# A change to a kernel

A Trainium2 kernel in raw Bass. Each change is traced through the code before it is run; then its result is given, and at the end why.

## The inputs

From the reference program:

~~~python
kernel_name = 'mk_seq_preln_d4_jaxref_r8_8fc7a2'
~~~

The reference program's inputs, by name, type and shape:

~~~text
L0_attn_x: float32 [4, 512, 128]
L0_attn_g1: float32 [128]
L0_attn_b1: float32 [128]
L0_attn_Wqkv_a: float32 [128, 384]
L0_attn_bqkv_a: float32 [384]
L0_attn_Wp_a: float32 [128, 128]
L0_attn_bp_a: float32 [128]
L0_attn_Wqkv_s: float32 [128, 384]
L0_attn_bqkv_s: float32 [384]
L0_attn_Wo_s: float32 [128, 128]
L0_attn_bo_s: float32 [128]
L0_attn_Wo: float32 [128, 128]
L0_attn_bo: float32 [128]
L0_attn_gm: float32 [128]
L0_attn_bm: float32 [128]
L0_attn_W1: float32 [128, 512]
L0_attn_b1m: float32 [512]
L0_attn_W2: float32 [512, 128]
L0_attn_b2m: float32 [128]
L0_ffn_gate_w: float32 [8, 128]
L0_ffn_experts_gate_up: float32 [8, 352, 128]
L0_ffn_experts_down: float32 [8, 128, 176]
L0_ffn_shared_gate_w: float32 [352, 128]
L0_ffn_shared_up_w: float32 [352, 128]
L0_ffn_shared_down_w: float32 [128, 352]
L0_ffn_shared_expert_gate_w: float32 [1, 128]
L1_attn_ln_g: float32 [128]
L1_attn_ln_b: float32 [128]
L1_attn_qkv_w: float32 [384, 128]
L1_attn_qkv_b: float32 [384]
L1_attn_gate_w: float32 [128, 128]
L1_attn_gate_b: float32 [128]
L1_attn_proj_w: float32 [128, 128]
L1_attn_proj_b: float32 [128]
L1_ffn_gate_w: float32 [16, 128]
L1_ffn_gate_bias: float32 [16]
L1_ffn_Wg: float32 [16, 64, 128]
L1_ffn_Wu: float32 [16, 64, 128]
L1_ffn_Wd: float32 [16, 128, 64]
L1_ffn_Ws_g: float32 [128, 128]
L1_ffn_Ws_u: float32 [128, 128]
L1_ffn_Ws_d: float32 [128, 128]
L2_attn_ln_w: float32 [128]
L2_attn_ln_b: float32 [128]
L2_attn_Wi: float32 [64, 128]
L2_attn_bi: float32 [64]
L2_attn_Wf: float32 [64, 128]
L2_attn_bf: float32 [64]
L2_attn_Wz: float32 [64, 128]
L2_attn_bz: float32 [64]
L2_attn_Wo: float32 [64, 128]
L2_attn_bo: float32 [64]
L2_attn_Wp: float32 [128, 64]
L2_attn_bp: float32 [128]
L2_ffn_W_fc: float32 [512, 128]
L2_ffn_W_proj: float32 [128, 512]
L3_attn_wq: float32 [128, 128]
L3_attn_bq: float32 [128]
L3_attn_wk: float32 [128, 128]
L3_attn_bk: float32 [128]
L3_attn_wv: float32 [128, 128]
L3_attn_bv: float32 [128]
L3_attn_wo: float32 [128, 128]
L3_attn_bo: float32 [128]
L3_ffn_router_w: float32 [128, 8]
L3_ffn_router_b: float32 [8]
L3_ffn_w1: float32 [8, 128, 512]
L3_ffn_b1: float32 [8, 512]
L3_ffn_gate: float32 [8, 512]
L3_ffn_w2: float32 [8, 512, 128]
L3_ffn_b2: float32 [8, 128]
L3_ffn_sw1: float32 [128, 256]
L3_ffn_sb1: float32 [256]
L3_ffn_sgate: float32 [256]
L3_ffn_sw2: float32 [256, 128]
L3_ffn_sb2: float32 [128]
L3_ffn_shared_weight: float32 []
L3_ffn_ln_g: float32 [128]
L3_ffn_ln_b: float32 [128]
~~~

## The kernel

This version passes the check below. Parts that the changes do not touch are left out, as marked.

~~~python
from contextlib import ExitStack
import numpy as np
import concourse.bass as bass
from concourse import mybir
F32 = mybir.dt.float32
BF16 = mybir.dt.bfloat16
ALU = mybir.AluOpType
ACT = mybir.ActivationFunctionType
AX = mybir.AxisListType
P = 128
B, L, D, H = 2, 512, 128, 16
E = D // H
NT = B * L // P
# ... lines 14 to 27 left out
MOE = {"L0": dict(blocks=14, experts=8, table=9, topk=2, glu=True),
       "L1": dict(blocks=9, experts=16, table=17, topk=4, glu=True),
       "L3": dict(blocks=34, experts=8, table=9, topk=2, glu=False)}
# ... lines 31 to 95 left out
def lay_out(x):
# ... lines 97 to 110 left out
    for n in ("g1", "b1", "gm", "bm", "bp_a", "bo_s"):
# ... lines 112 to 151 left out
    a.put("gate", np.concatenate([columns(P, g["L3_ffn_gate"].reshape(-1)), columns(P, g["L3_ffn_sgate"])], 1))
    a.put("b1", np.concatenate([columns(P, g["L3_ffn_b1"].reshape(-1)), columns(P, g["L3_ffn_sb1"])], 1))
# ... lines 154 to 169 left out
    gate = padded(np.concatenate([gu[:, :176].reshape(-1, D), g["L0_ffn_shared_gate_w"]], 0).T, n0)
# ... lines 171 to 173 left out
    streams["L0"] = (np.concatenate([blocks_in(gate), blocks_in(up)], 2).reshape(-1, 2 * P), down.T)
    gate = np.concatenate([g["L1_ffn_Wg"].reshape(-1, D), g["L1_ffn_Ws_g"]], 0).T
    up = np.concatenate([g["L1_ffn_Wu"].reshape(-1, D), g["L1_ffn_Ws_u"]], 0).T
    down = np.concatenate([g["L1_ffn_Wd"].transpose(1, 0, 2).reshape(D, -1), g["L1_ffn_Ws_d"]], 1)
    streams["L1"] = (np.concatenate([blocks_in(gate), blocks_in(up)], 2).reshape(-1, 2 * P), down.T)
# ... lines 179 to 196 left out
def unit_loop(eng, n, body):
# ... lines 198 to 200 left out
    with eng.Fori(1, last) as i:
# ... lines 202 to 205 left out
def program(nc, T, at, shapes, stop=99):
    with ExitStack() as ctx, ExitStack() as ctx_loop:
        def sb(name, shape, dt=F32):
            return ctx.enter_context(nc.sbuf_tensor(name, shape, dt))
        sems = {}
        def S(name):
            if name not in sems:
                sems[name] = phase["sems"].enter_context(nc.semaphore(name.replace(".", "_")))
            return sems[name]
        ONCE = {n: ctx.enter_context(nc.semaphore(n)) for n in
                ("x_first", "rows_in", "cf_in", "cb_in", "ones_in", "wall_L0", "wall_L1", "wall_L2", "wall_L3",
                 "column_zero", "zero_in", "v_ready", "half_ready", "stack_zero", "q_zero")}
        PS = ctx.enter_context(nc.psum_tensor("PS", [P, 8, 512], F32))
        X = sb("X", [P, NT, D])
        A = sb("A", [P, NT, D])
# ... lines 221 to 246 left out
        small = sb("small", [P, 8, NT])
# ... lines 248 to 254 left out
        b1g = sb("b1g", [P, 34, 2])
# ... lines 256 to 258 left out
        vec = sb("vec", [P, 4])
# ... lines 260 to 262 left out
        def w(layer, name, a=0, b=None):
            o, n, r = at[layer][name]
            return WALL[layer][0:r, o + a:o + (n if b is None else b)]
# ... lines 266 to 284 left out
        def flat(buf):
            return buf[:, :, :].rearrange("p t d -> p (t d)")
        with nc.Block() as once:
            @once.sync
            def _(sp):
                sp.dma_start(BIG[:, 3, :], T["x"][0:P, :]).then_inc(ONCE["x_first"], 16)
                sp.dma_start(WALL["L0"][:, :], T["wL0"]).then_inc(ONCE["wall_L0"], 16)
                sp.dma_start(ROWS[:, :], T["rows"]).then_inc(ONCE["rows_in"], 16)
                sp.dma_start(CF[:, :], T["cf"]).then_inc(ONCE["cf_in"], 16)
                sp.dma_start(CB[:, :], T["cb"]).then_inc(ONCE["cb_in"], 16)
                for n in ("L1", "L2", "L3"):
                    sp.dma_start(WALL[n][:, :], T["w" + n]).then_inc(ONCE["wall_" + n], 16)
                sp.wait_ge(ONCE["stack_zero"], 1)
                sp.dma_start(KS[M_ROW:M_ROW + 3, :, :].rearrange("p h t -> p (h t)"), T["ones_rows"]
                             ).then_inc(ONCE["ones_in"], 16)
            @once.vector
            def _(v):
                v.memset(QS[:, :, :].rearrange("p h t -> p (h t)").bitcast(F32), 0.0).then_inc(ONCE["q_zero"], 1)
            @once.scalar
            def _(act):
                act.wait_ge(ONCE["column_zero"], 1)
                k = KS[:, :, :].rearrange("p h t -> p (h t)").bitcast(F32)
                act.activation(k, small[:, 6, 0:1].to_broadcast([P, H * TOK // 2]), ACT.Copy
                               ).then_inc(ONCE["stack_zero"], 1)
            @once.gpsimd
            def _(g):
                g.memset(small[:, 6, :], 0.0).then_inc(ONCE["column_zero"], 1)
                g.memset(small[:, 7, :], -0.5).then_inc(ONCE["half_ready"], 1)
                g.memset(zero[:, :], 0.0).then_inc(ONCE["zero_in"], 1)
                g.memset(V[:, :, :, :], 0.0).then_inc(ONCE["v_ready"], 1)
                g.wait_ge(ONCE["v_ready"], 1)
                g.memset(V[:, :, :, E], 1.0).then_inc(ONCE["v_ready"], 1)
        NORMS = {
            "n0": (tok(BIG[:, 3, :]), True, [(A2, NTT, (w("L0", "g1"), w("L0", "b1")))]),
            "n0m": (tok(T0), False, [(tok(T1), T2, (w("L0", "gm"), w("L0", "bm")))]),
            "n0f": (X, False, [(A, AT, None)]),
            "n1": (X, True, [(A, AT, None), (A2, NTT, (w("L1", "ln_g"), w("L1", "ln_b")))]),
            "n1f": (X, False, [(A, AT, None)]),
            "n2": (X, True, [(A2, NTT, (w("L2", "ln_w"), w("L2", "ln_b")))]),
            "n2f": (X, False, [(A, AT, None)]),
            "n3": (X, False, [(A, NTT, None)]),
            "n3f": (X, False, [(A, AT, None)]),
# ... lines 327 to 331 left out
        def wait_norm(eng, k, n):
            eng.wait_ge(S("norm_in"), TURNED_AT[k] + n)
        def vector_norm(v, k, before=None):
# ... lines 335 to 343 left out
            def normed(dst, rstd, signal):
                for t in range(NT):
                    if t % TPB == 0:
                        v.wait_ge(S("norm_rstd"), 2 * NORM_AT[k] + t // TPB + 1)
                    v.tensor_scalar(dst[:, t, :], src[:, t, :], moments[:, t, 0:1], small[:, rstd, t:t + 1],
                                    ALU.subtract, ALU.mult).then_inc(S(k + signal), 1)
            if k == "n0":
                normed(A2, 5, "_second")
                normed(A, 1, "_first")
            else:
                if not second or len(turns) == 2:
                    normed(tok(T1) if k == "n0m" else A, 1, "_first")
                if second:
                    normed(A2, 5, "_second")
        def gpsimd_norm(g, k, chain):
            first = not NORMS[k][1] or k != "n2"
            for hf in range(2):
                ts = slice(TPB * hf, TPB * (hf + 1))
                g.wait_ge(S("norm_moments"), NT * NORM_AT[k] + TPB * (hf + 1))
                var = moments[:, ts, 1]
                if first:
                    chain(g.tensor_scalar(small[:, 0, ts], var, EPS, None, ALU.add))
                if NORMS[k][1]:
                    chain(g.tensor_scalar(small[:, 4, ts], var, 1.0 + EPS, EPS * EPS, ALU.mult, ALU.add))
                if first:
                    last = g.tensor_tensor(small[:, 1, ts], small[:, 0, ts], small[:, 7, ts], ALU.pow)
                if NORMS[k][1]:
                    last = g.tensor_tensor(small[:, 5, ts], small[:, 4, ts], small[:, 7, ts], ALU.pow)
                last.then_inc(S("norm_rstd"), 1)
        def tensor_norm(pe, k):
            for s, (src, _, affine) in enumerate(NORMS[k][2]):
                for hf in range(2):
                    pe.wait_ge(S(k + ("_second" if src is A2 else "_first")), TPB * (hf + 1))
# ... lines 377 to 382 stand in the diff
                    act.wait_ge(S("norm_turned"), TURNED_AT[k] + 2 * s + hf + 1)
                    if affine is None:
                        i = act.activation(dst[:, half(hf)], bank(2 * s + hf), ACT.Copy)
                    else:
                        i = act.activation(dst[:, half(hf)], bank(2 * s + hf), ACT.Identity,
                                           bias=affine[1], scale=affine[0])
                    i.then_inc(S("norm_in"), 1)
        LAYER = {"a": "L0", "s": "L0", "l": "L1", "f": "L3"}
        FROM = {"a": "n0", "s": "n0", "l": "n1", "f": "n3"}
        LINEAR = {"s": (SCALE, 1.0, 1e-4, 1e-6), "l": (None, None, 0.0, 1e-5)}
        def tensor_qkv(pe, a):
            lay = LAYER[a]
            pe.wait_ge(ONCE["wall_" + lay], 16)
            if a == "a":
                pe.wait_ge(ONCE["rows_in"], 16)
            if a == "s":
                pe.wait_ge(S("a.ot"), 2)
            if a == "l":
                for hf in range(2):
                    wait_norm(pe, "n1", hf + 1)
                    pe.matmul(bank(4 + hf), w(lay, "gate_w"), AT[:, half(hf)], start=True, stop=True
                              ).then_inc(S("l.gate"), 1)
            def heads(hf):
                wait_norm(pe, FROM[a], hf + (3 if a == "l" else 1))
                for i, m in enumerate(("_wq", "_wk")):
                    pe.matmul(bank(2 * i + hf), w(lay, a + m), NTT[:, half(hf)], start=True, stop=True
                              ).then_inc(S(a + ".qk"), 1)
            def gate_mean(hf):
                pe.wait_ge(S("l.gate_sig"), hf + 1)
                for t in range(TPB):
                    last = pe.matmul(PS[:, 6 + hf, t:t + 1], T2[:, tile(TPB * hf + t)], cf("ones"),
                                     start=(t == 0), stop=True, skip_group_check=True)
                last.then_inc(S("l.gate_mean"), 1)
            def gate_row(hf):
                pe.wait_ge(S("l.gate_inverse"), hf + 1)
                for t in range(TPB):
                    last = pe.transpose(PS[:, 6 + hf, tile(t)], GM[:, TPB * hf + t:TPB * hf + t + 1]
                                        .to_broadcast([P, P]), cf("ident"))
                last.then_inc(S("l.gate_row"), 1)
            def values_of(hf):
                pe.matmul(bank(4 + hf), row("ones"), row4(a + "_bv"), start=True, stop=True, skip_group_check=True)
                for t in range(TPB):
                    last = pe.matmul(PS[:, 4 + hf, tile(t)], NTT[:, tile(TPB * hf + t)], w(lay, a + "_wv"),
                                     start=False, stop=True, skip_group_check=True)
                last.then_inc(S(a + ".v"), 1)
# ... lines 428 to 436 stand in the diff
            else:
                for hf in range(2):
                    heads(hf)
                    values_of(hf)
        def vector_v(v, a, hf):
            v.wait_ge(S(a + ".v"), hf + 1)
            if a == "a":
                v.wait_ge(ONCE["v_ready"], 2)
            v.tensor_copy(V[:, TPB * hf:TPB * (hf + 1), :, 0:E],
                          bank(4 + hf).rearrange("p (t h e) -> p t h e", t=TPB, h=H)
                          ).then_inc(S(a + ".v_in"), 1)
        def scalar_qk(act, a):
            lay = LAYER[a]
            if a == "l":
                for hf in range(2):
                    act.wait_ge(S("l.gate"), hf + 1)
                    act.activation(T2[:, half(hf)], bank(4 + hf), ACT.Sigmoid, bias=w("L1", "gate_b")
                                   ).then_inc(S("l.gate_sig"), 1)
            for hf in range(2):
                for i, dst in enumerate((T0, T1)):
                    n, dst, e, src = 2 * hf + i, dst[:, half(hf)], (T2, T3)[i][:, half(hf)], bank(2 * i + hf)
                    bias = w(lay, a + ("_bq", "_bk")[i])
                    if a == "l":
                        act.wait_ge(S("l.z"), n + 1)
                        act.activation(e, dst, ACT.Exp).then_inc(S("l.e"), 1)
                        act.wait_ge(S("l.e"), n + 1)
                        act.activation(dst, dst, ACT.Relu).then_inc(S("l.relu"), 1)
                    elif a == "s":
                        act.wait_ge(S("s.qk"), n + 1)
                        if i == 0:
                            act.wait_ge(S("s.bias"), 1)
                            bias = vec[:, 2:3]
                        act.activation(e, src, ACT.Exp, bias=bias, scale=SCALE if i == 0 else 1.0
# ... lines 470 to 486 left out
        def vector_qk(v, a, link):
            lay = LAYER[a]
            if a == "s":
                v.tensor_scalar(vec[:, 2:3], w("L0", "s_bq"), SCALE, None, ALU.mult).then_inc(S("s.bias"), 1)
            for hf in range(2):
                hs, ts = half(hf), slice(TPB * hf, TPB * (hf + 1))
                if a == "l":
                    v.wait_ge(S("l.gate_mean"), hf + 1)
                    link(v.tensor_scalar(GM[:, ts], PS[:, 6 + hf, 0:TPB], EPS, None, ALU.add))
                    v.reciprocal(GM[:, ts], GM[:, ts]).then_inc(S("l.gate_inverse"), 1)
                    v.wait_ge(S("l.gate_row"), hf + 1)
                    link(v.tensor_tensor(T3[:, hs], bank(6 + hf), T2[:, hs], ALU.mult))
                    for i, (dst, bias) in enumerate(((T0, "_bq"), (T1, "_bk"))):
                        v.wait_ge(S("l.qk"), 2 * hf + i + 1)
                        v.scalar_tensor_tensor(out=dst[:, hs], in0=bank(2 * i + hf), scalar=w(lay, a + bias),
                                               in1=T3[:, hs], op0=ALU.add, op1=ALU.mult).then_inc(S("l.z"), 1)
                if a in LINEAR:
                    for i, dst in enumerate((T0, T1)):
                        e = (T2, T3)[i][:, hs]
                        if a == "s":
                            v.wait_ge(S("s.e"), 2 * hf + i + 1)
                            link(v.tensor_scalar(e, e, 1.0, LINEAR[a][2], ALU.min, ALU.add))
                        v.wait_ge(S(a + ".relu"), 2 * hf + i + 1)
                        v.scalar_tensor_tensor(out=dst[:, hs], in0=e, scalar=1.0 + LINEAR[a][2], in1=dst[:, hs],
                                               op0=ALU.min, op1=ALU.add).then_inc(S(a + ".f"), 1)
                    v.wait_ge(S(a + ".f"), 2 * hf + 2)
                for i, (src, left) in enumerate(((T0, T2), (T1, T3))):
                    v.wait_ge(S(a + ".p0"), 2 * hf + i + 1)
                    v.tensor_tensor(left[:, hs], src[:, hs], parts_of(i, 0)[:, hs], ALU.subtract
                                    ).then_inc(S(a + ".r"), 1)
                vector_v(v, a, hf)
                for i, left in enumerate((T2, T3)):
                    v.wait_ge(S(a + ".p1"), 2 * hf + i + 1)
                    v.tensor_tensor(parts_of(i, 2)[:, hs], left[:, hs], parts_of(i, 1)[:, hs], ALU.subtract
                                    ).then_inc(S(a + ".p2"), 1)
        STACK_DMAS = 16 * (len(Q_PARTS) + len(K_PARTS))
        def sync_stacks(sp, a):
            sp.wait_ge(ONCE["stack_zero"], 1)
            sp.wait_ge(ONCE["q_zero"], 1)
            for hf in range(2):
                for part in range(3):
                    for i, (dst, groups) in enumerate(((QS, Q_PARTS), (KS, K_PARTS))):
                        sp.wait_ge(S(a + f".p{part}"), 2 * hf + i + 1)
                        for g, p in enumerate(groups):
                            if p == part:
                                sp.dma_start(dst[E * g:E * (g + 1), :, half(hf)], parts_of(i, part)[:, half(hf)]
# ... lines 533 to 539 stand in the diff
            b = n % 3
            if n >= 3:
                pe.wait_ge(S(a + ".max"), n - 2)
            if a == "a":
                lo = 1 if G % TPB == 0 else 0
                for j in range(2):
                    h = 2 * u + j
                    last = pe.matmul(PS[:, b, 256 * j + 128 * lo:256 * (j + 1)], QS[0:STACK, h, tile(G)],
                                     KS[0:STACK, h, P * (G - 1 + lo):P * (G + 1)], start=True, stop=True,
                                     skip_group_check=True)
            else:
                bt, g = divmod(G, GROUPS)
                qt, j = divmod(u, 4)
                last = pe.matmul(bank(b), QS[0:STACK, 4 * g + j, tile(TPB * bt + qt)],
                                 KS[0:STACK, 4 * g + j, half(bt)], start=True, stop=True)
            last.then_inc(S(a + ".s1"), 1)
        def max_1(v, a, n):
            pl = plan(a)
            G, u = divmod(n, pl["units"])
            v.wait_ge(S(a + ".s1"), n + 1)
            if a == "a":
                lo = P if G % TPB == 0 else 0
                if n >= 2:
                    v.wait_ge(S(a + ".max"), n - 1)
                for j in range(2):
                    at = 512 * (n % 2) + 256 * j
                    last = v.tensor_tensor_reduce(out=AT[:, at + lo:at + 256],
                                                  in0=PS[:, n % 3, 256 * j + lo:256 * (j + 1)],
                                                  in1=cb("mask_q")[:, lo:256], scale=1.0, scalar=-3e38,
                                                  op0=ALU.add, op1=ALU.max,
                                                  accum_out=MX[:, G % 2, 2 * u + j:2 * u + j + 1])
                last.then_inc(S(a + ".max"), 1)
            else:
                v.tensor_reduce(MX[:, G % 2, u:u + 1], bank(n % 3), AX.X, ALU.max, negate=True
                                ).then_inc(S(a + ".max"), 1)
        def max_parts(v, a, G, link):
            pl = plan(a)
            v.wait_ge(S(a + ".max"), (G + 1) * pl["units"])
# ... lines 578 to 586 left out
            if a == "a":
                link(v.tensor_scalar(out[0], m, -1.0, None, ALU.mult))
                link(v.scalar_tensor_tensor(out=left, in0=m, scalar=-1.0, in1=out[0], op0=ALU.mult, op1=ALU.subtract))
# ... lines 590 to 622 left out
        def score_2(pe, a, n):
            pl = plan(a)
            G, u = divmod(n, pl["units"])
# ... lines 626 to 645 left out
        def exp_2(act, a, n):
            pl = plan(a)
            act.wait_ge(S(a + ".s2"), n + 1)
            if n >= 8:
                act.wait_ge(S(a + ".pv"), (n - 8) // pl["per"] + 1)
            act.activation(PR[:, n % 8, :], bank(3 + n % 3), ACT.Exp, scale=SCALE).then_inc(S(a + ".exp"), 1)
        def values(pe, a, i):
            pl = plan(a)
            per = pl["per"]
            G, k = divmod(i, pl["units"] // per)
            pe.wait_ge(S(a + ".exp"), (i + 1) * per)
# ... lines 657 to 660 left out
            if a == "a":
                first = G % TPB == 0
                for c in range(1 if first else 0, 2):
                    for j in range(4):
                        u = i * per + j // 2
# ... lines 666 to 669 left out
            else:
                bt, g = divmod(G, GROUPS)
                for j in range(4):
                    last = pe.matmul(PS[32 * j:32 * j + 32, 6, :], V[:, TPB * bt + k, 4 * g + j, :],
                                     PR[:, (i * per + j) % 8, :], start=(k == 0), stop=(k == 3),
                                     tile_position=(0, 32 * j))
            last.then_inc(S(a + ".pv"), 1)
        def copy_out(act, a, G):
            pl = plan(a)
            act.wait_ge(S(a + ".pv"), (G + 1) * (pl["units"] // pl["per"]))
# ... lines 680 to 690 left out
        def steps(a):
            pl = plan(a)
            n, u = 8 * pl["units"], pl["units"]
            for s in range(-pl["lead"], n):
                one = s + pl["lead"]
                turn = one // u - 1 if one % u == pl["turn"] and one >= u and one // u <= 8 else None
                yield s, (one if one < n else None), turn
        def tensor_softmax(pe, a):
# ... lines 699 to 701 left out
            pe.wait_ge(ONCE["ones_in"], 16)
            pe.wait_ge(ONCE["cb_in"], 16)
            for s, one, turn in steps(a):
                if one == 4 * pl["units"]:
# ... lines 706 to 708 left out
                if turn is not None:
                    turn_max(pe, a, turn)
                if s >= 0:
                    score_2(pe, a, s)
                    if s % pl["per"] == pl["per"] - 1 and s >= pl["per"]:
                        values(pe, a, s // pl["per"] - 1)
                if s == 7 * pl["units"] + 1:
                    tensor_gather(pe, a, 0)
            values(pe, a, 8 * pl["units"] // pl["per"] - 1)
            tensor_gather(pe, a, 1)
        def scalar_softmax(act, a):
            pl = plan(a)
            for s, _, turn in steps(a):
                if turn is not None:
                    copy_max(act, a, turn)
                if s >= 0:
                    exp_2(act, a, s)
                    if s % pl["units"] == pl["per"] + 1 and s >= pl["units"]:
                        copy_out(act, a, s // pl["units"] - 1)
            copy_out(act, a, 7)
        def vector_softmax(v, a, link):
            pl = plan(a)
            for n in range(8 * pl["units"]):
                max_1(v, a, n)
                if n % pl["units"] == pl["units"] - 1:
                    max_parts(v, a, n // pl["units"], link)
# ... lines 735 to 793 left out
        def vector_linear(v, a, link):
# ... lines 795 to 800 left out
            for n in range(NT):
                if n % TPB < TPB - 1:
# ... lines 803 to 805 left out
                    v.tensor_tensor(SM[:, (n + 1) % 2, :], bank(4), cf("block"), ALU.mult
                                    ).then_inc(S(a + ".state_in"), 1)
                for g in range(GROUPS):
# ... lines 809 to 812 left out
                    v.tensor_tensor(PR[:, i % 4, :].rearrange("p (j q) -> p j q", j=4),
                                    bank(i % 2).rearrange("p (j q) -> p j q", j=4), mask, ALU.mult
# ... lines 815 to 832 left out
        def tensor_gather(pe, a, hf):
# ... lines 834 to 837 left out
            else:
                pe.wait_ge(S(a + ".exp" if hf else a + ".max"), 8 * plan(a)["units"])
# ... lines 840 to 856 left out
        def vector_divide(v, a, hf):
            v.tensor_tensor(OT[:, half(hf)], bank(gather_banks(a, hf)[0]), T3[:, half(hf)], ALU.mult
# ... lines 859 to 874 left out
        def vector_back(v, name, dst, other, link, hf):
            v.wait_ge(S(name), hf + 1)
            ts = slice(TPB * hf, TPB * (hf + 1))
            link(v.tensor_tensor(dst[:, ts, :], bank(4 + hf).rearrange("p (t d) -> p t d", t=TPB),
                                 other[:, ts, :], ALU.add))
# ... lines 880 to 914 left out
        def tensor_experts(pe, m):
            c = MOE[m]
            units, t3, E1 = 2 * c["blocks"], 3 * c["table"], c["table"]
# ... lines 918 to 969 left out
            last4 = (units - 1) // 4
# ... lines 971 to 976 left out
            for u in range(4 * last4, units):
                if u + 1 < units:
# ... lines 979 to 996 left out
        def vector_experts(v, m, link):
            c = MOE[m]
            def unit(n, q):
# ... lines 1000 to 1004 left out
                v.tensor_tensor(PR[:, 4 + s, :], src, bank(2 * s + 1), ALU.mult).then_inc(S(m + ".gated"), 1)
                v.wait_ge(S(m + ".gated"), n + 1)
                v.tensor_tensor(HID(s), PR[:, 4 + s, :], bank((4, 7)[s]), ALU.mult).then_inc(S(m + ".hid"), 1)
# ... lines 1008 to 1011 left out
        def tensor_experts_3(pe):
            E1 = MOE["L3"]["table"]
            tensor_router(pe, "L3")
# ... lines 1015 to 1033 left out
            def expert(e, units=UNITS, more=True):
                for q in range(units):
                    if isinstance(e, int) and e * UNITS + q == 0:
                        pass
                    elif q + 1 < units:
# ... lines 1039 to 1052 left out
                    last = pe.matmul(PS[:, 4 + 3 * hf, tile(t)], C32[0:E1, tile(TPB * hf + t)], w("L3", "b2"),
                                     start=(t == 0), stop=True, skip_group_check=True)
# ... lines 1055 to 1059 left out
        def scalar_experts_3(act):
            E1 = MOE["L3"]["table"]
            act.wait_ge(S("L3.b1g"), 1)
            flat_b1g = b1g[:, :, :].rearrange("p b c -> p (b c)")
            def expert(e, first=0, units=UNITS):
                for q in range(first, units):
# ... lines 1066 to 1073 left out
                    act.activation(PR[:, q % 4, :], bank(q % 4), ACT.Gelu, bias=GB[:, q // 2, 0:1],
# ... lines 1075 to 1083 left out
        def vector_experts_3(v, link):
            def expert(e, done, before=None):
# ... lines 1086 to 1090 left out
                for hf in range(2):
                    v.wait_ge(S("L3.down"), done + hf)
                    for t in range(TPB):
                        to = T0[:, tile(TPB * hf + t)]
                        last = v.scalar_tensor_tensor(out=to, in0=PS[:, 6 - hf, tile(t)],
                                                      scalar=CE[:, TPB * hf + t:TPB * hf + t + 1],
                                                      in1=to, op0=ALU.mult, op1=ALU.add)
# ... lines 1098 to 1105 left out
        def rank_of(v, link, s, n, k, before, out, scratch, scratch2):
# ... lines 1107 to 1116 left out
            link(v.tensor_tensor(s2, s2, bf, ALU.mult))
            link(v.tensor_tensor(s1, s1, s2, ALU.add))
            link(v.tensor_reduce(out, s1, AX.X, ALU.add))
            link(v.tensor_scalar(out, out, float(k) - 0.5, None, ALU.is_lt))
        def top_of(v, link, s, n, k, out):
# ... lines 1122 to 1130 left out
            v.tensor_reduce(small[:, 3, :], above, AX.X, ALU.add)
            link(v.tensor_tensor_scan(T2[:, 384:384 + NT * n], cf(f"keep{n}"), T2[:, 256:256 + NT * n], 0.0,
                                      ALU.mult, ALU.add))
            link(v.tensor_tensor(nth, nth, small[:, 3, :].unsqueeze(2).to_broadcast([P, NT, n]), ALU.add))
            link(v.scalar_tensor_tensor(out=same, in0=nth, scalar=float(k), in1=same, op0=ALU.is_le, op1=ALU.mult))
            link(v.tensor_tensor(out, above, same, ALU.add))
        def bc(ap, n):
            return ap.unsqueeze(2).to_broadcast([P, NT, n])
        def vector_route(v, m, link):
# ... lines 1140 to 1145 left out
            r1 = small[:, 2, :]
# ... lines 1147 to 1149 left out
            if m == "L3":
                link(v.tensor_tensor(lg[:, :, 0:8], lp[:, :, 0:8],
                                     w("L3", "router3_b").unsqueeze(1).to_broadcast([P, NT, 8]), ALU.add))
            else:
                link(v.tensor_copy(lg[:, :, 0:NR], lp[:, :, 0:NR]))
            if m == "L1":
# ... lines 1156 to 1159 left out
                link(v.tensor_tensor(sfc, sc, w("L1", "router1_b").unsqueeze(1).to_broadcast([P, NT, 16]), ALU.add))
# ... lines 1161 to 1171 left out
                link(v.tensor_tensor(gs, best, second, ALU.add))
# ... lines 1173 to 1176 left out
                link(v.tensor_tensor(mk, g4, chosen, ALU.mult))
                low = T1[:, 448:480]
                link(v.tensor_scalar(low, T1[:, 288:320], -NEG, NEG, ALU.mult, ALU.add))
                link(v.tensor_tensor(mk, mk, low.unsqueeze(2).to_broadcast([P, 32, 4]), ALU.add))
                mt = T1[:, 320:448].rearrange("p (t e) -> p t e", t=NT)
                top_of(v, link, mt, 16, 4, sel)
                link(v.tensor_tensor(sel, sel, sc, ALU.mult))
                link(v.tensor_reduce(r1, sel, AX.X, ALU.add))
                link(v.tensor_scalar(r1, r1, 1e-20, None, ALU.add))
                link(v.reciprocal(r1, r1))
                link(v.tensor_tensor(sel, sel, bc(r1, 16), ALU.mult))
                link(v.tensor_scalar(CW[:, :, 0:16], sel, 2.5, None, ALU.mult))
                link(v.memset(CW[:, :, 16], 1.0))
            else:
                link(v.tensor_reduce(r1, lg[:, :, 0:8], AX.X, ALU.max))
                v.tensor_tensor(tmp, lg[:, :, 0:8], bc(r1, 8), ALU.subtract).then_inc(S(m + ".lg"), 1)
                v.wait_ge(S(m + ".sg"), 1)
                link(v.tensor_reduce(r1, sc, AX.X, ALU.add))
                link(v.reciprocal(r1, r1))
                link(v.tensor_tensor(sc, sc, bc(r1, 8), ALU.mult))
                top_of(v, link, sc, 8, 2, sel)
                if m == "L0":
                    link(v.tensor_tensor(CW[:, :, 0:8], sel, sc, ALU.mult))
                    v.wait_ge(S("L0.sw"), 1)
                    link(v.tensor_copy(CW[:, :, 8], small[:, 6, :]))
                else:
                    link(v.tensor_tensor(sel, sel, sc, ALU.mult))
                    link(v.tensor_reduce(r1, sel, AX.X, ALU.add))
                    link(v.reciprocal(r1, r1))
                    link(v.tensor_tensor(CW[:, :, 0:8], sel, bc(r1, 8), ALU.mult))
                    v.wait_ge(S("L3.sw"), 1)
                    v.tensor_copy(CW[:, :, 8], vec[:, 0:1].to_broadcast([P, NT])).then_inc(S("L3.cp"), 1)
                    v.wait_ge(S("L3.cp"), 1)
                    return
            n3 = 3 * E1
            cp = CPV(m).rearrange("p t (a e) -> p t a e", a=3)
            cw, left = CW[:, :, 0:E1], CWR[:, :, 0:E1]
            link(v.tensor_copy(cp[:, :, 0, :], cw))
            link(v.tensor_tensor(left, cw, cp[:, :, 0, :], ALU.subtract))
            link(v.tensor_copy(cp[:, :, 1, :], left))
            v.tensor_tensor(cp[:, :, 2, :], left, cp[:, :, 1, :], ALU.subtract).then_inc(S(m + ".cp"), 1)
        def scalar_route(act, m):
            c = MOE[m]
            n = c["experts"]
            act.wait_ge(S(m + ".lg"), 1)
            fn = ACT.Sigmoid if m == "L1" else ACT.Exp
            act.activation(T0[:, 256:256 + NT * n], T0[:, 768:768 + NT * n], fn).then_inc(S(m + ".sg"), 1)
            if m == "L0":
                act.activation(small[:, 6, :], T0[:, 0:NT * 32].rearrange("p (t e) -> p t e", t=NT)[:, :, 8],
                               ACT.Sigmoid).then_inc(S("L0.sw"), 1)
            if m == "L3":
                act.activation(vec[:, 0:1], w("L3", "shared_w"), ACT.Sigmoid).then_inc(S("L3.sw"), 1)
        def vector_add_experts(v, m, link, hf):
            v.wait_ge(S(m + ".down"), 2 * MOE[m]["blocks"] - 1 + hf)
# ... lines 1231 to 1240 stand in the diff
            phase["sems"], phase["block"] = ExitStack(), ExitStack()
            return phase["block"].enter_context(nc.Block())
        def end_phase():
            phase["block"].close()
            numbers = sorted(x.num for x in sems.values())
            assert numbers == list(range(numbers[0], numbers[0] + len(numbers)))
            nc.all_engine_barrier(sems_to_clear=range(numbers[0], numbers[-1] + 1))
            phase["sems"].close()
            sems.clear()
        def SPIKES(n):
            return PR[:, 6 + n % 2, :].bitcast(BF16)[:, HALF * (n // 2 % 2):HALF * (n // 2 % 2 + 1)]
        block = begin_phase()
        @block.sync
        def _(sp):
            sp.wait_ge(ONCE["x_first"], 16)
            sp.dma_start(flat(X), BIG[:, 3, :]).then_inc(S("x_in"), 16)
            sync_stacks(sp, "a")
            sync_max(sp, "a")
            sync_stacks(sp, "s")
            if stop > 1:
                sync_experts(sp, "L0")
            if stop > 2:
                sync_stacks(sp, "l")
            if stop > 3:
                sync_experts(sp, "L1")
        @block.gpsimd
        def _(g):
            chain = Link(g, S("gpsimd_chain"))
            g.wait_ge(ONCE["half_ready"], 1)
# ... lines 1270 to 1279 stand in the diff
            act.wait_ge(S("a.proj"), 2)
# ... lines 1281 to 1286 stand in the diff
                    act.wait_ge(S("mlp.up"), 2 * m + hf + 1)
# ... lines 1288 to 1302 stand in the diff
        @block.vector
        def _(v):
            link = Link(v, S("vector_chain"))
            v.wait_ge(ONCE["x_first"], 16)
            v.wait_ge(ONCE["wall_L0"], 16)
            v.wait_ge(ONCE["cf_in"], 16)
            vector_norm(v, "n0")
            vector_qk(v, "a", link)
            vector_softmax(v, "a", link)
            vector_qk(v, "s", link)
            vector_linear(v, "s", link)
            v.wait_ge(S("a.sum"), 1)
            for hf in range(2):
                v.wait_ge(S("s.proj"), hf + 1)
                v.scalar_tensor_tensor(out=flat(A2)[:, half(hf)], in0=bank(6 + hf), scalar=w("L0", "bo_s"),
                                       in1=flat(A2)[:, half(hf)], op0=ALU.add, op1=ALU.add
                                       ).then_inc(S("s.sum"), 1)
            vector_norm(v, "n0m", lambda hf: vector_back(v, "mixed", tok(T0), A, link, hf))
            v.wait_ge(S("x_in"), 16)
            link(v.tensor_tensor(flat(X), flat(X), T0[:, :], ALU.add))
            if stop > 1:
                vector_norm(v, "n0f", lambda hf: vector_back(v, "mlp.back", X, X, link, hf))
                vector_route(v, "L0", link)
                vector_experts(v, "L0", link)
            if stop > 2:
                v.wait_ge(ONCE["wall_L1"], 16)
                vector_norm(v, "n1", lambda hf: vector_add_experts(v, "L0", link, hf))
                vector_qk(v, "l", link)
                vector_linear(v, "l", link)
            if stop > 3:
                vector_norm(v, "n1f", lambda hf: vector_back(v, "l.back", X, X, link, hf))
# ... lines 1334 to 1338 left out
        def _(pe):
            pe.wait_ge(ONCE["cf_in"], 16)
            pe.wait_ge(ONCE["zero_in"], 1)
# ... lines 1342 to 1354 left out
            tensor_back(pe, "mixed", "bo", lambda k, t: flat(A2)[:, tile(t)], lambda k, t: w("L0", "Wo"),
# ... lines 1356 to 1370 left out
                tensor_experts(pe, "L0")
            if stop > 2:
                tensor_norm(pe, "n1")
                tensor_qkv(pe, "l")
                tensor_linear(pe, "l")
                tensor_back(pe, "l.back", "proj_b", lambda k, t: OT[:, tile(t)], lambda k, t: w("L1", "proj_w"),
                            ready=lambda hf: pe.wait_ge(S("l.ot"), hf + 1))
            if stop > 3:
                tensor_norm(pe, "n1f")
                tensor_experts(pe, "L1")
        end_phase()
        block = begin_phase()
        @block.sync
        def _(sp):
            if stop > 6:
                sync_stacks(sp, "f")
                sync_max(sp, "f")
            if stop > 7:
                sync_experts(sp, "L3")
            if stop > 6:
                sp.wait_ge(S("f.gathered"), 2)
                sp.dma_start(BIG[:, 3, :], T["x"][bass.ds((pass_ + 1) * P, P), :]).then_inc(S("next_x"), 16)
                sp.wait_ge(S("next_x"), 16)
            for hf in range(2):
                sp.wait_ge(S("x_final"), TPB * (hf + 1))
                sp.dma_start(T["out"][bass.ds(pass_ * P, P), half(hf)], flat(X)[:, half(hf)]
                             ).then_inc(S("out_done"), 16)
            sp.wait_ge(S("out_done"), 32)
# ... lines 1399 to 1404 stand in the diff
            if stop > 7:
                for hf in range(2):
                    ts = slice(TPB * hf, TPB * (hf + 1))
                    g.wait_ge(S("y_moments"), TPB * (hf + 1))
                    chain(g.tensor_scalar(small[:, 0, ts], moments[:, ts, 1], EPS, None, ALU.add))
                    g.tensor_tensor(small[:, 1, ts], small[:, 0, ts], small[:, 7, ts], ALU.pow
                                    ).then_inc(S("y_rstd"), 1)
        @block.scalar
        def _(act):
# ... lines 1414 to 1419 stand in the diff
                act.activation(T1[:, half(1)], bank(3), ACT.Sigmoid, bias=w("L2", "bo")).then_inc(S("g.z"), 1)
                act.wait_ge(S("g.arg"), 1)
                act.activation(T2[:, :], T2[:, :], ACT.Exp).then_inc(S("g.exp"), 1)
                act.wait_ge(S("g.c"), 1)
                act.activation(T3[:, half(1)], T3[:, half(0)], ACT.Tanh).then_inc(S("g.tanh"), 1)
            if stop > 5:
                scalar_norm(act, "n2f")
                for m in range(4):
                    for hf in range(2):
                        n = 2 * m + hf
                        act.wait_ge(S("spk.up"), n + 1)
                        if n >= 4:
                            act.wait_ge(S("spk.h"), n - 3)
                        act.activation(PR[:, n % 4, :], bank(n % 4), ACT.Relu).then_inc(S("spk.relu"), 1)
                def spiked(hf):
                    for step in range(SPIKE_STEPS):
                        n = SPIKE_STEPS * hf + step
                        sign = PR[:, 4 + n % 2, :]
                        act.wait_ge(S("spk.step"), n + 1)
                        if n >= 2:
                            act.wait_ge(S("spk.spiked"), n - 1)
                        act.activation(sign, (T0, T1)[step % 2][:, half(hf)], ACT.Sign, scale=-0.5,
                                       bias=small[:, 7, 0:1]).then_inc(S("spk.sign"), 1)
                        act.wait_ge(S("spk.sign"), n + 1)
                        if n >= 4:
                            act.wait_ge(S("spk.counted"), n - 3)
                        act.activation(SPIKES(n), sign, ACT.Relu).then_inc(S("spk.spiked"), 1)
                spiked(0)
                spiked(1)
            if stop > 6:
                act.wait_ge(ONCE["wall_L3"], 16)
                scalar_norm(act, "n3")
# ... lines 1452 to 1466 stand in the diff
                li, lf = T0[:, half(0)], T0[:, half(1)]
                v.wait_ge(S("g.proj"), 2)
                link(v.tensor_scalar(li, bank(0), w("L2", "bi"), 20.0, ALU.add, ALU.min))
                link(v.tensor_scalar(lf, bank(1), w("L2", "bf"), 20.0, ALU.add, ALU.min))
                link(v.tensor_scalar(T0[:, :], T0[:, :], -20.0, None, ALU.max))
                ms = BIG[:, 0, 0:513]
                link(v.memset(BIG[:, 0, 0:1], 0.0))
                link(v.tensor_tensor_scan(ms[:, 1:513], lf, li, 0.0, ALU.add, ALU.max))
                link(v.tensor_tensor(lf, lf, ms[:, 0:512], ALU.add))
                link(v.tensor_tensor(T2[:, half(0)], li, ms[:, 1:513], ALU.subtract))
                v.tensor_tensor(T2[:, half(1)], lf, ms[:, 1:513], ALU.subtract).then_inc(S("g.arg"), 1)
                v.wait_ge(S("g.exp"), 1)
                v.wait_ge(S("g.z"), 2)
                link(v.tensor_tensor(T2[:, half(0)], T2[:, half(0)], T1[:, half(0)], ALU.mult))
                v.tensor_tensor_scan(T3[:, half(0)], T2[:, half(1)], T2[:, half(0)], 0.0, ALU.mult, ALU.add
                                     ).then_inc(S("g.c"), 1)
                v.wait_ge(S("g.tanh"), 1)
                v.tensor_tensor(OT[:, half(0)], T1[:, half(1)], T3[:, half(1)], ALU.mult).then_inc(S("g.h"), 1)
            if stop > 5:
                vector_norm(v, "n2f", lambda hf: vector_back(v, "g.back", X, X, link, hf))
                for n in range(8):
                    v.wait_ge(S("spk.relu"), n + 1)
                    v.scalar_tensor_tensor(out=BIG[:, n // 2, half(n % 2)], in0=bank(n % 4), scalar=0.0,
                                           in1=PR[:, n % 4, :], op0=ALU.max, op1=ALU.mult
                                           ).then_inc(S("spk.h"), 1)
                def spikes(hf):
                    v.wait_ge(S("spk.back"), hf + 1)
                    y, u = bank(4 + hf), T3[:, half(hf)]
                    m = [T0[:, half(hf)], T1[:, half(hf)]]
                    v.tensor_scalar(m[0], y, -1.0, None, ALU.mult).then_inc(S("spk.step"), 1)
                    v.wait_ge(S("spk.step"), SPIKE_STEPS * hf + 1)
                    for step in range(1, SPIKE_STEPS):
                        old, new = m[(step - 1) % 2], m[step % 2]
                        link(v.scalar_tensor_tensor(out=u, in0=old, scalar=0.9, in1=y,
                                                    op0=ALU.mult, op1=ALU.subtract))
                        if step >= 2:
                            v.wait_ge(S("spk.sign"), SPIKE_STEPS * hf + step - 1)
                        v.scalar_tensor_tensor(out=new, in0=old, scalar=-1.0, in1=u,
                                               op0=ALU.is_lt, op1=ALU.add).then_inc(S("spk.step"), 1)
                        v.wait_ge(S("spk.step"), SPIKE_STEPS * hf + step + 1)
                    v.wait_ge(S("spk.counted"), SPIKE_STEPS * (hf + 1))
                    ts = slice(TPB * hf, TPB * (hf + 1))
                    link(v.scalar_tensor_tensor(out=X[:, ts, :], in0=bank(6 + hf).rearrange("p (t d) -> p t d", t=TPB),
                                                scalar=1.0 / SPIKE_STEPS, in1=X[:, ts, :],
                                                op0=ALU.mult, op1=ALU.add))
# ... lines 1512 to 1514 left out
            if stop > 6:
                v.wait_ge(ONCE["wall_L3"], 16)
# ... lines 1517 to 1519 left out
            if stop > 7:
                vector_norm(v, "n3f", lambda hf: vector_back(v, "f.back", X, X, link, hf))
                vector_route(v, "L3", link)
                shift = w("L3", "ln_b3").unsqueeze(1).to_broadcast([P, NT, D])
                link(v.tensor_tensor(X[:, :, :], X[:, :, :], shift, ALU.add))
# ... lines 1525 to 1534 left out
                for t in range(NT):
                    v.scalar_tensor_tensor(out=tok(T1)[:, t, :], in0=y[:, t, :], scalar=moments[:, t, 0:1],
                                           in1=w("L3", "ln_g3"), op0=ALU.subtract, op1=ALU.mult
                                           ).then_inc(S("y_scaled"), 1)
                for t in range(NT):
# ... lines 1540 to 1542 left out
                    v.scalar_tensor_tensor(out=X[:, t, :], in0=tok(T1)[:, t, :], scalar=small[:, 1, t:t + 1],
                                           in1=X[:, t, :], op0=ALU.mult, op1=ALU.add
                                           ).then_inc(S("x_final"), 1)
            else:
                v.memset(vec[:, 3:4], 0.0).then_inc(S("x_final"), 2 * TPB)
# ... lines 1548 to 1590 left out
class Link:
    def __init__(self, eng, sem):
        self.eng, self.sem, self.n = eng, sem, 0
    def __call__(self, instruction):
        self.n += 1
        instruction.then_inc(self.sem, 1)
        self.eng.wait_ge(self.sem, self.n)
STOP = 99
def kernel(**inputs):
# ... lines 1600 to 1603 left out
    T = {n: nc.dram_tensor("in_" + n, a.shape, mybir.dt.from_np(a.dtype), kind="ExternalInput").ap()
         for n, a in arrays.items()}
    T = {n: ap.bitcast(BF16) if arrays[n].dtype == np.uint16 else ap for n, ap in T.items()}
    T["out"] = nc.dram_tensor("out", (PASSES * P, NT * D), F32, kind="ExternalOutput").ap()
# ... lines 1608 to 1611 left out
~~~

## The check

Each version is built for the chip and then run in the instruction-level simulator with its race detector on. The run must end, and the outputs must be finite and agree with the reference within bounds. A version can fail by a data race, a semaphore race, a deadlock, NaN or inf, wrong values, a read of memory that it has not written, or a refusal by the build. The simulator fills memory that was never written with NaN and refuses most reads of bytes that still belong to an earlier tile. The race detector takes semaphore waits and drains, with what follows from them, as order. Queue order serves between TensorE's matmuls and transposes, except in the row-tile case below; on another engine it does not order a compute instruction's write after an earlier compute instruction's read, whatever the distance. It also counts as data races, when nothing orders them, two engines on one PSUM bank and 32-partition quadrant, reads included; two matmuls from different row tiles of one tiling mode into one bank and quadrant; and two Pool instructions in which different Q7 cores both read or both write the same 16 partitions, the cores being counted from each operand's start partition. A wait on an engine's compute instruction covers its earlier compute instructions. Most reads of SBUF or PSUM bytes last written under another tensor's name are refused, padding included.

## Change 1, to the kernel above

~~~diff
--- before.py
+++ after.py
@@ -377,6 +377,8 @@
                     for t in range(TPB):
                         last = pe.transpose(PS[:, 2 * s + hf, tile(t)], src[:, TPB * hf + t, :], cf("ident"))
                     last.then_inc(S("norm_turned"), 1)
+        def scalar_ready(link, fn):
+            link(link.eng.activation(vec[:, 1:2], small[:, 7, 0:1], fn))
         def scalar_norm(act, k):
             for s, (_, dst, affine) in enumerate(NORMS[k][2]):
                 for hf in range(2):
@@ -428,9 +430,9 @@
             if a == "l":
                 heads(0)
                 gate_mean(0)
-                heads(1)
                 gate_mean(1)
                 gate_row(0)
+                heads(1)
                 values_of(0)
                 gate_row(1)
                 values_of(1)
@@ -533,7 +535,7 @@
                                              ).then_inc(S(a + f".stacked{hf}"), 16)
         def plan(a):
             u = 8 if a == "a" else 16
-            return dict(units=u, per=2, lead=14, turn=3) if a == "a" else dict(units=u, per=4, lead=24, turn=2)
+            return dict(units=u, per=2, lead=18, turn=4) if a == "a" else dict(units=u, per=4, lead=24, turn=2)
         def score_1(pe, a, n):
             pl = plan(a)
             G, u = divmod(n, pl["units"])
@@ -1231,10 +1233,8 @@
             ts = slice(TPB * hf, TPB * (hf + 1))
             y = bank(6 - hf).rearrange("p (t d) -> p t d", t=TPB)
             if m == "L1":
-                link(v.tensor_tensor(A[:, ts, :], A[:, ts, :], y, ALU.add))
-                link(v.tensor_tensor(X[:, ts, :], X[:, ts, :], A[:, ts, :], ALU.add))
-            else:
-                link(v.tensor_tensor(X[:, ts, :], X[:, ts, :], y, ALU.add))
+                v.wait_ge(S("x_plus_norm"), 1)
+            link(v.tensor_tensor(X[:, ts, :], X[:, ts, :], y, ALU.add))
         pass_ = ctx_loop.enter_context(nc.Fori(0, PASSES))
         phase = {}
         def begin_phase():
@@ -1270,10 +1270,14 @@
             for i, k in enumerate(("n0", "n0m", "n0f", "n1", "n1f")):
                 if stop >= i:
                     gpsimd_norm(g, k, chain)
+            if stop > 3:
+                g.wait_ge(S("n1f_first"), NT)
+                g.tensor_tensor(flat(X), flat(X), flat(A), ALU.add).then_inc(S("x_plus_norm"), 1)
         @block.scalar
         def _(act):
             link = Link(act, S("scalar_chain"))
             act.wait_ge(ONCE["wall_L0"], 16)
+            act.wait_ge(ONCE["half_ready"], 1)
             scalar_norm(act, "n0")
             scalar_qk(act, "a")
             scalar_softmax(act, "a")
@@ -1281,6 +1285,7 @@
             act.activation(flat(A2), bank(6, 2), ACT.Identity, bias=w("L0", "bp_a")).then_inc(S("a.sum"), 1)
             scalar_qk(act, "s")
             scalar_linear(act, "s")
+            scalar_ready(link, ACT.Gelu)
             scalar_norm(act, "n0m")
             for m in range(4):
                 for hf in range(2):
@@ -1288,15 +1293,18 @@
                     act.activation(BIG[:, m, half(hf)], bank((2 * m + hf) % 4), ACT.Gelu,
                                    bias=w("L0", "b1m", m, m + 1)).then_inc(S("mlp.gelu"), 1)
             if stop > 1:
+                scalar_ready(link, ACT.Exp)
                 scalar_norm(act, "n0f")
                 scalar_route(act, "L0")
                 scalar_experts(act, "L0", link)
             if stop > 2:
                 act.wait_ge(ONCE["wall_L1"], 16)
+                scalar_ready(link, ACT.Sigmoid)
                 scalar_norm(act, "n1")
                 scalar_qk(act, "l")
                 scalar_linear(act, "l")
             if stop > 3:
+                scalar_ready(link, ACT.Sigmoid)
                 scalar_norm(act, "n1f")
                 scalar_route(act, "L1")
                 scalar_experts(act, "L1", link)
@@ -1399,6 +1407,9 @@
         @block.gpsimd
         def _(g):
             chain = Link(g, S("gpsimd_chain"))
+            g.wait_ge(ONCE["wall_L3"], 16)
+            chain(g.tensor_tensor(b1g[:, :, 0], w("L3", "b1"), w("L3", "gate"), ALU.mult))
+            g.tensor_copy(b1g[:, :, 1], w("L3", "gate")).then_inc(S("L3.b1g"), 1)
             for i, k in enumerate(("n2", "n2f", "n3", "n3f")):
                 if stop > i + 4:
                     gpsimd_norm(g, k, chain)
@@ -1414,6 +1425,8 @@
             link = Link(act, S("scalar_chain"))
             if stop > 4:
                 act.wait_ge(ONCE["wall_L2"], 16)
+                act.wait_ge(ONCE["half_ready"], 1)
+                scalar_ready(link, ACT.Tanh)
                 scalar_norm(act, "n2")
                 act.wait_ge(S("g.proj"), 4)
                 act.activation(T1[:, half(0)], bank(2), ACT.Tanh, bias=w("L2", "bz")).then_inc(S("g.z"), 1)
@@ -1452,15 +1465,13 @@
                 scalar_qk(act, "f")
                 scalar_softmax(act, "f")
             if stop > 7:
+                scalar_ready(link, ACT.Exp)
                 scalar_norm(act, "n3f")
                 scalar_route(act, "L3")
                 scalar_experts_3(act)
         @block.vector
         def _(v):
             link = Link(v, S("vector_chain"))
-            v.wait_ge(ONCE["wall_L3"], 16)
-            v.tensor_tensor(b1g[:, :, 0], w("L3", "b1"), w("L3", "gate"), ALU.mult)
-            v.tensor_copy(b1g[:, :, 1], w("L3", "gate")).then_inc(S("L3.b1g"), 1)
             if stop > 4:
                 v.wait_ge(ONCE["wall_L2"], 16)
                 vector_norm(v, "n2")
~~~

### Trace

1. Hunks in diff order.
- `scalar_ready` is defined: one activation from `small[:, 7, 0:1]` into `vec[:, 1:2]`, linked on `scalar_chain`.
- `tensor_qkv` for "l": `heads(1)` moves behind `gate_mean(1)` and `gate_row(0)`. Banks 1 and 3 (heads) and 6 and 7 (gate) are concerned.
- `plan("a")`: lead 14 to 18, turn 3 to 4.
- `vector_add_experts` for L1: the two adds through `A` become a wait on `x_plus_norm` and one add into `X`.
- Pool, first phase: `X + A` into `X`, after `n1f_first` reaches `NT`.
- ScalarE, first phase: a wait on `half_ready` and four `scalar_ready` calls.
- Pool, second phase: `b1g` is built here, after `wall_L3`.
- ScalarE, second phase: a wait on `half_ready` and two `scalar_ready` calls.
- VectorE, second phase: the `wall_L3` wait and the `b1g` build are removed.

2. `scalar_ready`. Is the input written before the first read? `g.memset(small[:, 7, :], -0.5).then_inc(ONCE["half_ready"], 1)` writes it, and both scalar programs wait `half_ready` before the first call. At -0.5, Gelu, Exp, Sigmoid and Tanh are all finite. The Trainium skill's page on ScalarE gives the activation this elementwise form with SBUF operands, so a `[P, 1]` SBUF source and destination are legal.

3. Does column 1 of `vec` collide? Printed uses are column 0 (`L3.sw`), column 2 (`s.bias`) and column 3 (the stub ending), which are other bytes. No printed line reads column 1. Successive writes of column 1 are ordered by `Link`: each call increments and then waits for its own count. `scalar_experts(act, "L0", link)` shares the object, so `self.n` and the semaphore stay in step. Across phases the barrier clears `scalar_chain` and a new `Link` starts at 0.

4. `heads(1)`. New PE order for "l": gate(0), gate(1), heads(0), gate_mean(0), gate_mean(1), gate_row(0), heads(1), values_of(0), gate_row(1), values_of(1). Can PE and VectorE wait on each other? `gate_row(0)` waits `l.gate_inverse` 1. VectorE reaches that after `l.gate_mean` 1 and one linked add, with no `l.qk` wait before it. VectorE then needs `l.gate_row` 1 and `l.qk` 1 and 2, all issued by then. `l.v` 1 follows heads(1), whose only wait is `norm_in` for the fourth turn. ScalarE finishes `scalar_norm(act, "n1")` before `scalar_qk`, so that wait needs nothing later. For hf=1, VectorE needs gate_mean 2, gate_row 2, `l.qk` 3 and 4, all without a return edge. No cycle.

5. Banks in that order. heads(1) writes banks 1 and 3, the n1 turn banks of s=0 hf=1 and s=1 hf=1. ScalarE reads those in increments 2 and 4 of `norm_in`, and `wait_norm(..., 4)` covers both. gate_mean(1) writes bank 7 and gate_row(0) bank 6, whose VectorE read of column means precedes `l.gate_inverse`. While VectorE reads bank 6, PE is on banks 1 and 3, then 4. Bank 4 was read by the Sigmoid that `l.gate_sig` 1 covers. The `l.qk` increments still come q0, k0, q1, k1. No conflict.

6. `plan("a")`: units 8, steps s from -18 to 63, one = s + 18. First trip: s=-18, one=0. Turn G is at one = 8(G+1)+4 = 8G+12. G=0 falls at one=12, s=-6; G=3 at one=36, s=18; G=7 at one=68, s=50. At one=76, `one // u <= 8` fails, so there are exactly eight turns. score_2 of group G starts at s=8G, six steps after turn G at s=8G-6. For G=7 that is 50 against 56.

7. Can the longer lead block? score_1(n) waits `a.max` >= n-2. At one=8G+12 PE has needed max 8G+10, which includes two units of group G+1, so VectorE is already past `max_parts(G)`. VectorE's `max_1` waits only on score_1 and its own count. ScalarE runs the same `steps`: copy_max(G) at s=8G-6, after exp_2 up to 8G-7, whose score_2 PE issued earlier. Banks 0 to 2 and 3 to 5 are indexed by n%3, and `PR` by n%8 of s, so none depend on the lead.

8. `MX[:, G % 2]`: group G+2 reuses the slot only after `max_parts(G)` in VectorE's own sequence, with linked reads, and this sequence does not depend on the lead. The second stack half is needed at one=32, now s=14; `sync_stacks` waits only on qk results, complete before the softmax on ScalarE. The first gather is at s=57, after turn 7 (s=50) and the last score_1 (s=45).

9. The turn step is now s ≡ 2 mod 8, formerly 5. Group G's values run at s=8G+3 to 8G+9 and copy_out(G) at 8G+11. So turn_max sits between two groups' values and copy_max comes one step before copy_out. Would a turn that waits on copy_out close a cycle? It could, but the turn would need such a wait only if it shared the values bank. The printed "f" values use bank 6, while the score banks are 0 to 5. The body of `turn_max` and the "a" values' target are left out; the printed lines show no such wait. This stays a residual doubt.

10. Pool's `X + A`. `n1f` is `(X, False, [(A, AT, None)])`, so `normed(A, 1, "_first")` increments `n1f_first` eight times, last after t=7 has read X and written A. Waiting for `NT` = 8 therefore covers VectorE's earlier moment reads, the linked `vector_back` writes of X and all of A. PE reads only `A` for the transposes, and Pool only reads `A`. Both inputs and the output start at partition 0 in SBUF, so each Q7 core stays on its own partitions and PSUM is not involved.

11. Who touches X next? `vector_add_experts` now waits `x_plus_norm` 1 before `X + y`. The removed form gave X + (A + y); the new one gives (X + A) + y, different only by rounding. X and A had to survive the experts before, so neither can be expert scratch. Both hf calls wait for the same 1, which is legal as it is never decremented in the phase. The new semaphore is cleared with the phase's set.

12. `b1g`. Pool waits `wall_L3`, writes column 0 with a chained multiply, then column 1, and signals `L3.b1g`; ScalarE waits that in `scalar_experts_3`. The operands have the shapes VectorE used and lie in SBUF. The chain wait completes column 0 before the copy. The previous pass's readers are behind the phase barrier.

13. Removed VectorE wait: VectorE still has `v.wait_ge(ONCE["wall_L3"], 16)` under `stop > 6`, before n3 and the later L3 reads. n2, g and spikes read L2 columns only. That closes.

14. Weighing: no fault is found in the printed lines. The riskiest new access is Pool's in-place write of X, closed on one side by `g.wait_ge(S("n1f_first"), NT)` and on the other by `v.wait_ge(S("x_plus_norm"), 1)`. The remaining doubt is the unprinted turn code under the new phase. The forecast is that the version passes.

Verdict before the run: it passes the check (chance of passing: 83 in 100).

### Result

The version passed the check.

## Why change 1 passed

A near version deadlocked:

~~~text
DeadlockException: Deadlock detected!
simulate(): machine quiescent with 59 timeline(s) still parked — deadlock:
  core 0 I-1788: parked on SemWait { wait: SyncWait { sync_type: semaphore, id: 234, ant_name: Some("l_v"), wait_mode: sem_ge_imm, wait_value: Some(1), wait_reg: None }, receive_overhead_ns: 7 }
  core 0 I-286: parked on SemWait { wait: SyncWait { sync_type: semaphore, id: 137, ant_name: Some("l_p2"), wait_mode: sem_ge_imm, wait_value: Some(1), wait_reg: None }, receive_overhead_ns: 0 }
[cut]
~~~

From that version to this one:

~~~diff
--- before.py
+++ after.py
@@ -434,6 +434,6 @@
                 gate_row(0)
                 heads(1)
+                values_of(0)
                 gate_row(1)
-                values_of(0)
                 values_of(1)
             else:
~~~

The place that could most easily have broken is the reordered "l" sequence in `tensor_qkv`. `values_of(0)` stands before `gate_row(1)`, and that order keeps it right.

`gate_row(1)` waits for `l.gate_inverse` 2. VectorE raises that count only in its second trip of `vector_qk`. The first trip contains `vector_v(v, a, hf)`, which begins `v.wait_ge(S(a + ".v"), hf + 1)`, so it needs `l.v` 1. Only `values_of(0)` gives that increment. Here nothing between `gate_row(0)` and `values_of(0)` needs the second trip: `heads(1)` waits only for the norm turns.

The near version put `gate_row(1)` ahead of `values_of(0)`. TensorE then waited for `l.gate_inverse` 2 while VectorE waited for `l.v` 1. The message shows I-1788 parked on `l_v` at 1, likely VectorE in `vector_v`. I-286, parked on `l_p2` at 1, is likely the wait in `sync_stacks`; VectorE increments `.p2` after `vector_v`. The message as printed does not show TensorE's own wait.

The deciding rule comes from the code: each engine's program meets its waits in order, so an increment must not stand behind a wait that needs it.

On a chip. No chip run of this version is shown, and a pass in the simulator leaves that open.

The trace in hindsight. Step 4 decided it: it placed `l.v` 1 behind `heads(1)` alone. It did not state that `gate_row(1)` waits for `l.gate_inverse` 2, which VectorE gives only after `l.v` 1, so the ordering that the near version broke was left implicit. Its words "all without a return edge" are false for `gate_row` 2, which needs VectorE's own `l.gate_inverse` 2; that edge closes no cycle here, because VectorE gives it before it waits for `gate_row` 2, and the `l.v` 1 that VectorE needs before it comes from `values_of(0)`, which stands before `gate_row(1)`.

Step 7 is false for the last group: "At one=8G+12 PE has needed max 8G+10". With G=7 that would be 66, but `a.max` reaches only 64, and the last `score_1` is n=63, waiting for 61. The claim holds for G=0 to 6. Step 9 has the same fault: the loop ends at s=63, so for G=7 the last `values` call and `copy_out` come after the loop, not at s=65 and s=67. Step 8's "`sync_stacks` waits only on qk results" is also not exact: it waits for `stack_zero` and `q_zero` too, and the `.p2` counts come from VectorE, not ScalarE.

Steps 7 and 9 leaned on left-out turn code; the pass settles step 9's doubt for the simulator. Step 14 ranked Pool's write of `X` as riskiest, while the near run failed in the order checked in step 4.

To carry over. When matmul groups are reordered on one engine, list for each wait which increments the other engine must already have received to get there, across loop trips, and check that none of them is issued behind that wait.
